# A change to a kernel

A Trainium2 kernel in raw Bass. Each change is traced through the code before it is run; then its result is given, and at the end why.

## The inputs

The reference program's inputs, by name, type and shape:

~~~text
x: float32 [64, 128, 256]
adj: int32 [64, 128, 128]
L0_gnn_ln1_g: float32 [256]
L0_gnn_ln1_b: float32 [256]
L0_gnn_ln2_g: float32 [256]
L0_gnn_ln2_b: float32 [256]
L0_gnn_wq: float32 [256, 256]
L0_gnn_bq: float32 [256]
L0_gnn_wk: float32 [256, 256]
L0_gnn_bk: float32 [256]
L0_gnn_wv: float32 [256, 256]
L0_gnn_bv: float32 [256]
L0_gnn_wo: float32 [256, 256]
L0_gnn_bo: float32 [256]
L0_gnn_w1: float32 [256, 1024]
L0_gnn_b1: float32 [1024]
L0_gnn_w2: float32 [1024, 256]
L0_gnn_b2: float32 [256]
L1_gnn_Wq: float32 [256, 256]
L1_gnn_Wk: float32 [256, 256]
L1_gnn_Wv: float32 [256, 256]
L1_gnn_Wo: float32 [256, 256]
L1_gnn_bo: float32 [256]
L1_gnn_gamma: float32 [256]
L1_gnn_beta: float32 [256]
~~~

## The kernel

This version passes the check below. Parts that the changes do not touch are left out, as marked.

~~~python
import concourse.bass as bass
from concourse import mybir
from contextlib import ExitStack
GRAPHS, NODES, D = 64, 128, 256
HEADS = 8
HD = D // HEADS
HIDDEN = 4 * D
PER = 4
GROUPS = GRAPHS // PER + 1
TOK = PER * NODES
KT = D // 128
HT = HIDDEN // 128
# ... lines 13 to 21 left out
def size(g):
    return 2 if isinstance(g, int) and g in (0, GROUPS - 1) else PER
# ... lines 24 to 27 left out
def pair0(g):
    return 0 if isinstance(g, int) and g == 0 else 2 * g - 1
def ln0(g):
    return 0 if isinstance(g, int) and g == 0 else 13 * g - 6
def ln_end(g):
    return ln0(g) + 3 * size(g) + 1
def is_last(g):
    return isinstance(g, int) and g == GROUPS - 1
def toks(g):
    return slice(0, NODES * size(g))
def of_pair(q):
    return slice(2 * q, 2 * q + 2)
def build(nc, x, adj, ln1_g, ln1_b, ln2_g, ln2_b, wq, bq, wk, bk, wv, bv, wo, bo, w1, b1, w2, b2,
# ... lines 41 to 43 left out
    def group_of(t, inner, g):
        if isinstance(g, int) and g == 0:
            return t[0:2].rearrange(f"b {inner} -> n b {inner[-1]}")
        if isinstance(g, int) and g == GROUPS - 1:
            return t[GRAPHS - 2:GRAPHS].rearrange(f"b {inner} -> n b {inner[-1]}")
        return t[2:GRAPHS - 2].rearrange(f"(g b) {inner} -> g n b {inner[-1]}", b=PER)[g - 1]
    with ExitStack() as ctx:
        def sb(name, shape, dt=f32):
            return ctx.enter_context(nc.sbuf_tensor(name, shape, dt))
        def sem(name):
            return ctx.enter_context(nc.semaphore(name))
# ... lines 55 to 74 left out
        xs = sb("xs", [128, PER, D])
# ... lines 76 to 82 left out
        x_bo = sb("x_bo", [128, PER, D])
        nx = sb("nx", [128, PER, D])
        nxT = parts("nxT", [128, KT, TOK])
# ... lines 86 to 95 left out
        x1_b2 = sb("x1_b2", [128, PER, D])
        n2T = parts("n2T", [128, KT, TOK])
        hT = parts("hT", [128, HT, TOK])
        x2 = sb("x2", [128, PER, D])
# ... lines 100 to 102 left out
        vo = sb("vo", [128, PER, D])
        p1 = sb("p1", [128, PER, NODES])
        p1T = sb("p1T", [128, PER, NODES])
        neg_max1 = sb("neg_max1", [128, PER])
        sum1 = sb("sum1", [128, PER])
        rsum1 = sb("rsum1", [128, PER])
        y = sb("y", [128, PER, D])
        own = {"x2": xs[:, 0:2, :], "y": xs[:, 2:4, :], "x2T_f": qT, "x2T": nxT, "tT": kT, "vo": x_bo,
               "p1": adj_s, "p1T": bias0}
# ... lines 112 to 122 stand in the diff
        def home(n, g):
            return (own if is_last(g) else usual)[n]
        def flat(t):
            return t.rearrange("p t n -> p (t n)")
        def square(t):
            return flat(t).rearrange("p (t n) -> p t n", t=KT)
# ... lines 129 to 131 left out
        raw["wo"] = kT[:, :, 2 * NODES:]
        w1_raw = (flat(x2T_f[:, :, :]), flat(tT[:, :, :]))
# ... lines 134 to 136 left out
        lns = {n: dict(stats=sb(f"stats{n}", [128, PER, 6]), mv=sb(f"mv{n}", [128, PER, 2]),
                       ve=sb(f"ve{n}", [128, PER]), rstd=sb(f"rstd{n}", [128, PER])) for n in (1, 2, 3, 4)}
# ... lines 139 to 168 left out
        x0_load, x_load = sem("x0_load"), sem("x_load")
# ... lines 170 to 178 left out
        pe_nxT = sem("pe_nxT")
        pe_k, pe_q, pe_v = sem("pe_k"), sem("pe_q"), sem("pe_v")
        pe_s, pe_pT, pe_av, pe_wo = sem("pe_s"), sem("pe_pT"), sem("pe_av"), sem("pe_wo")
        pe_n2T = sem("pe_n2T")
        pe_up, pe_down = sem("pe_up"), sem("pe_down")
# ... lines 184 to 186 left out
        act_nxT = sem("act_nxT")
        act_k, act_q, act_v = sem("act_k"), sem("act_q"), sem("act_v")
        act_p, act_pT = sem("act_p"), sem("act_pT")
# ... lines 190 to 194 left out
        act_p1, act_p1T = sem("act_p1"), sem("act_p1T")
        ln_dve = {n: sem(f"ln{n}_dve") for n in (1, 2, 3)}
        dve_nxT = sem("dve_nxT")
# ... lines 198 to 203 stand in the diff
        dve_h = sem("dve_h")
        dve_x2 = sem("dve_x2")
        dve_x2T = sem("dve_x2T")
# ... lines 207 to 215 left out
        pool_xbo, pool_x1b, pool_x2b = sem("pool_xbo"), sem("pool_x1b"), sem("pool_x2b")
# ... lines 217 to 219 left out
        VECS_ALL, ROWS_ALL, L1_ALL = 16 * len(vectors), 16 * len(row_loads), 16 * 4
        END = ((GROUPS - 2, 0), (GROUPS - 2, 1), (GROUPS - 1, 0))
        block = ctx.enter_context(nc.Block())
# ... lines 223 to 231 stand in the diff
                sp.dma_start(adj_i[:, 0:size(g), :], group_of(adj, "n k", g)).then_inc(adj_load, 16)
            def load_weight(n, dst, src):
                sp.dma_start(dst, src.rearrange("(t p) n -> p t n", p=128)).then_inc(w_load[n], 16)
# ... lines 235 to 240 stand in the diff
                    sp.dma_start(parked[q].rearrange("r b j a x -> j (r b) a x")[:, :, a, :],
                                 pT[32 * a:32 * a + 32, :, :, :].rearrange("p r b x -> p (r b) x")).then_inc(park_store[q], 16)
            def load_blocks(g, q):
                for u in pairs(g):
                    sp.wait_ge(park_store[u], 64 * g - 64)
                sp.dma_start(pT_of[q][:, :, :, :].rearrange("p r a x -> p r (a x)"),
                             parked[q].rearrange("r b j a x -> (b j) r (a x)")).then_inc(park_load[q], 16)
            def load_row(dst, src, signal):
                sp.dma_start(dst[:, :], src.rearrange("(a d) -> a d", a=1).to_broadcast([128, D])).then_inc(signal, 16)
            sp.dma_start(x_bo[:, 0:2, :], group_of(x, "n d", 0)).then_inc(x0_load, 16)
            load_weight("wk", raw["wk"], wk)
            for n, src, k in vectors[4:]:
                sp.dma_start(vec_rows[first_col[n]:first_col[n] + k, :], src.rearrange("(t p) -> t p", p=128)).then_inc(vec_load, 16)
            for n, src in (("wq", wq), ("wv", wv)):
                load_weight(n, raw[n], src)
            load_adj(0)
            load_x(1)
            load_weight("wo", raw["wo"], wo)
            load_row(rows["bo"], bo, bo_load)
            for t in range(KT):
                sp.dma_start(w1_raw[t], w1[128 * t:128 * t + 128]).then_inc(w_load["w1"], 16)
            for n, src in (("wq1", wq1), ("wk1", wk1), ("wv1", wv1), ("wo1", wo1)):
                sp.dma_start(raw[n], src.rearrange("(t p) n -> p t n", p=128)).then_inc(w_load["l1"], 16)
            load_adj(1)
            for i in range(2):
                load_weight("w2", w2_raw[i], w2[HIDDEN // 2 * i:HIDDEN // 2 * (i + 1)])
            for dst, src in row_loads:
                load_row(dst, src, row_load)
            load_adj(2)
# ... lines 270 to 294 stand in the diff
                sp.dma_start(out[graph0(GROUPS - 2) + 2 * q:graph0(GROUPS - 2) + 2 * q + 2].rearrange("b n d -> n b d"),
                             y[:, of_pair(q), :]).then_inc(out_store, 16)
            for b in range(2):
                sp.wait_ge(dve_out, PER + b + 1)
                sp.dma_start(out[GRAPHS - 2 + b], home("y", GROUPS - 1)[:, b, :]).then_inc(out_store, 16)
            sp.wait_ge(out_store, 16 * (GROUPS + 2))
        @block.tensor
        def _(pe):
# ... lines 303 to 308 left out
            def both(p, *index):
                return [part[index] for part in p]
# ... lines 311 to 340 left out
            def shifts_up(part):
# ... lines 342 to 344 left out
                else:
                    pe.wait_ge(dve_nxT, 4)
# ... lines 347 to 355 left out
            def l1_transpose(i):
                pe.wait_ge(w_load["l1"], L1_ALL)
                pe.wait_ge(*((dve_nxT, 4), (act_k, 4), (dve_h, 4))[i])
# ... lines 359 to 376 left out
            def norm_transpose(g):
                if isinstance(g, int) and g == 2:
                    pe.wait_ge(dve_l1, 1)
                pe.wait_ge(ln_dve[1], ln_end(g))
                if not (isinstance(g, int) and g < 3):
                    pe.wait_ge(act_p, 4 * pair0(g))
                for t in range(KT):
                    for b in range(size(g)):
                        last = tr(bank[at("nx", g)[t]][:, nodes(b)], nx[:, b, 128 * t:128 * t + 128], ident[:, :])
                    last.then_inc(pe_nxT, 1)
            def project_k(g, m):
                if isinstance(g, int) and g <= 2:
                    if g == 1:
                        pe.wait_ge(dve_nxT, 4)
                        pe.wait_ge(dve_shift, 7 + m)
# ... lines 392 to 397 stand in the diff
                               t == 0, t == KT - 1)
                last.then_inc(pe_k, 1)
            def project_q(g, m):
                if isinstance(g, int) and g < 3:
                    if m == 0 or g == 2:
                        pe.wait_ge(act_k, 2 * g + m + 1)
                    elif g == 1:
                        pe.wait_ge(act_l1, 1)
                for t in range(KT):
                    last = mm3(bank[at("q", g)[m]][:, toks(g)], both(wq_p, ALL, t, nodes(m)), both(nxT, ALL, t, toks(g)),
                               t == 0, t == KT - 1)
                last.then_inc(pe_q, 1)
            def project_v(g, q):
                if q == 0:
                    pe.wait_ge(dve_nxT, 2 * g + 2)
                if isinstance(g, int) and g == 1:
# ... lines 414 to 416 left out
                elif not (isinstance(g, int) and g < 3):
                    pe.wait_ge(*((dve_x1, pair0(g) - 1), (dve_vo, g - 2))[q])
# ... lines 419 to 422 left out
                last.then_inc(pe_v, 1)
            def scores(g, q):
# ... lines 425 to 427 left out
                if by_blocks(g):
                    if q == 1:
                        pe.wait_ge(act_p, 4 * pair0(g) + 4)
                    elif isinstance(g, int) and g == 2:
                        pe.wait_ge(dve_x1, pair0(g))
                elif q == 0:
                    pe.wait_ge(dve_x1, pair0(g))
# ... lines 435 to 437 left out
                for place in range(4):
                    b, t = 2 * q + place // 2, place % 2
                    for r in range(HPT):
                        part = slice(HD * r, HD * r + HD)
# ... lines 442 to 450 left out
            def attend(g, q):
                if by_blocks(g):
                    pe.wait_ge(park_load[q], 16 * g - 16)
                    if not is_last(g):
                        pe.wait_ge(dve_h, HT * g - HT + 7 + q)
# ... lines 456 to 484 left out
            def mlp_up(g, j, A):
                if j == 0:
                    pe.wait_ge(dve_n2T, 2 * g + 2)
                if is_last(g):
                    if j >= 4:
                        pe.wait_ge(dve_h, HT * g + j - 3)
                elif isinstance(g, int) and g == 0:
                    if j == 4:
                        pe.wait_ge(act_v, 2)
                    elif j == 6:
                        pe.wait_ge(dve_lo, SPLIT["qk1"])
                elif j == 2:
                    pe.wait_ge(dve_y, graph0(g) - 2 if not isinstance(g, int) or g > 1 else graph0(g))
                elif j == 3:
                    pe.wait_ge(dve_y, graph0(g))
                    if isinstance(g, int) and g == 1:
                        pe.wait_ge(act_v, pair0(g + 2))
                elif j >= 4:
                    pe.wait_ge(dve_h, HT * g + j - 3)
                for t in range(KT):
                    last = mm3(up_place(g, j), both(w1_p, ALL, t, nodes(j)), both(n2T, ALL, t, toks(g)),
                               t == 0, t == KT - 1)
                last.then_inc(pe_up, 1)
            def mlp_down(g, q, graphs=(0, 1)):
                if q == 0 and graphs[0] == 0:
                    pe.wait_ge(dve_h, HT * g + (7 if isinstance(g, int) and g == 0 else 5))
                for b in [2 * q + i for i in graphs]:
                    for i in range(HT):
                        j = hidden(g, i)
                        if b == 0:
                            pe.wait_ge(dve_h, HT * g + i + 1)
                        last = mm3(bank[at("down", g)[q]][:, row(b)], both(hT, ALL, j, nodes(b)), both(w2_p, ALL, j),
                                   i == 0, i == HT - 1)
                if graphs[-1] == 1:
                    last.then_inc(pe_down, 1)
            def last_down(g, b, tiles):
                if b == 0 and tiles[0] == 0:
                    pe.wait_ge(dve_h, HT * g + 5)
                for j in tiles:
                    if b == 0:
                        pe.wait_ge(dve_h, HT * g + j + 1)
                    last = mm3(bank[at("down", g)[b]][:, row(0)], both(hT, ALL, j, nodes(b)), both(w2_p, ALL, j),
                               j == 0, j == HT - 1)
                if tiles[-1] == HT - 1:
                    last.then_inc(pe_down, 1)
            def x2_transpose(g):
                pe.wait_ge(dve_x2, pair0(g) + (size(g) if is_last(g) else size(g) // 2))
# ... lines 532 to 555 left out
            def vo_project(g, q, P):
# ... lines 557 to 560 left out
                if P and q == 1:
                    pe.wait_ge(dve_x1, pair0(g + 1) + size(g + 1) // 2)
# ... lines 563 to 576 left out
            def attend1(g, q):
                if q == 0:
                    pe.wait_ge(act_p1T, g + 1)
                for b in (2 * q, 2 * q + 1):
                    last = mm(av1_place(g, b), home("p1T", g)[:, b, :], home("vo", g)[:, b, :], start=True, stop=True)
                    if is_last(g):
                        last.then_inc(pe_av1, 1)
                if not is_last(g):
                    last.then_inc(pe_av1, 1)
            def attend1_pairs(g):
                pe.wait_ge(act_vo, g + 1)
                if size(g) > 2:
                    pe.wait_ge(dve_vo, g)
# ... lines 590 to 600 stand in the diff
                project_q(gp, 1)
                attend(ga, 0)
                attend(ga, 1)
                scores(gp, 0)
                mlp_down(gb, 0)
                mlp_down(gb, 1, (0,))
                if size(gp) > 2:
                    scores(gp, 1)
                mlp_down(gb, 1, (1,))
                out_project(ga, 0)
                x2_transpose(gb)
                out_project(ga, 1)
                project_v(gp, 0)
                t_project(gb)
                vo_project(gb, 0, True)
                scores1(gb)
                vo_project(gb, 1, True)
                n2_transpose(ga, True)
                p1_transpose(gb)
                if size(gp) > 2:
                    project_v(gp, 1)
                pe.wait_ge(act_vo, gb + 1)
                attend1(gb, 0)
                pe.wait_ge(dve_vo, gb)
                if size(gp) > 2:
                    pe.wait_ge(act_v, pair0(gp) + 2)
                attend1(gb, 1)
            def first_turn():
# ... lines 629 to 636 left out
                pe.wait_ge(dve_x1, 2)
# ... lines 638 to 738 left out
            pe.wait_ge(dve_nxT, 2)
# ... lines 740 to 775 left out
        def _(act):
# ... lines 777 to 779 left out
            def identity(dst, src, **kw):
                return run(dst, src, ACT.Identity, **kw)
# ... lines 782 to 802 left out
                act.wait_ge(pe_l1, 1 + i)
                run(l1_T[n], bank[l1_bank[i]][:, :].rearrange("p (c d) -> p c d", c=KT), ACT.Identity).then_inc(act_l1, 1)
            def nxT_copy(g):
# ... lines 806 to 811 stand in the diff
                    act.wait_ge(pe_s, pair0(g))
                    if isinstance(g, int) and g == 1:
                        act.wait_ge(dve_wo, 1)
                run(kT[:, t, toks(g)], bank[at("k", g)[t]][:, toks(g)], ACT.Identity, bias=cols["bk"][:, t:t + 1]).then_inc(act_k, 1)
            def q_copy(g, t):
                act.wait_ge(pe_q, 2 * g + t + 1)
                run(qT[:, t, toks(g)], bank[at("q", g)[t]][:, toks(g)], ACT.Identity, bias=cols["bq"][:, t:t + 1]).then_inc(act_q, 1)
            def v_copy(g, q):
                act.wait_ge(pe_v, pair0(g) + q + 1)
                act.wait_ge(pe_av, pair0(g) - 1 if q == 0 and not (isinstance(g, int) and g < 2) else pair0(g))
                identity(v[:, of_pair(q), :, :],
                         bank[at("v", g)[q]][:, :].rearrange("p (b h d) -> p b h d", b=2, h=HEADS)).then_inc(act_v, 1)
            def exps(g, q, r):
# ... lines 825 to 830 left out
                for place in range(4):
                    scored, part = bank[r][:, NODES * place:NODES * place + NODES], p_s[:, r, place, :]
# ... lines 833 to 835 left out
                last.then_inc(act_p, 1)
# ... lines 837 to 842 left out
            def attn_high(g, q):
                act.wait_ge(pe_av, pair0(g) + q + 1)
                act.wait_ge(pe_wo, pair0(g))
                identity(avT_of[q][0], bank[at("av", g)[q]][:, :].rearrange("p (h n) -> p h n", h=4)).then_inc(act_attn, 1)
            def n2T_copy(g):
                for t in range(KT):
                    act.wait_ge(pe_n2T, 2 * g + t + 1)
                    identity(n2T[0][:, t, toks(g)], bank[at("n2", g)[t]][:, toks(g)]).then_inc(act_n2T, 1)
            def gelu(g, i):
# ... lines 852 to 856 left out
                else:
                    act.wait_ge(pe_up, HT * g + j + 1)
                h = up_place(g, j)
                run(h, h, ACT.Gelu, bias=cols["b1"][:, j:j + 1]).then_inc(act_h, 1)
                act.wait_ge(act_h, HT * g + i + 1)
                act.wait_ge(pe_down, pair0(g))
                identity(hT[0][:, j, toks(g)], h).then_inc(act_h_hi, 1)
            def x2T_copy(g, tiles=range(KT)):
                for t in tiles:
                    act.wait_ge(pe_x2T, 2 * g + t + 1)
                    identity(home("x2T_f", g)[:, t, toks(g)], bank[at("x2", g)[t]][:, toks(g)]).then_inc(act_x2T, 1)
            def x2T_high(g, tiles=range(KT)):
                for t in tiles:
                    act.wait_ge(act_x2T, 2 * g + t + 1)
                    identity(home("x2T", g)[0][:, t, toks(g)], home("x2T_f", g)[:, t, toks(g)]).then_inc(act_x2T_hi, 1)
            def last_x2T(g):
                for t in range(KT):
                    act.wait_ge(pe_x2T, 2 * g + t + 1)
                    identity(home("x2T", g)[0][:, t, toks(g)], bank[at("x2", g)[t]][:, toks(g)]).then_inc(act_x2T_hi, 1)
                for t in range(KT):
                    act.wait_ge(dve_x2T, 2 * g + t + 1)
                    identity(home("x2T_f", g)[:, t, toks(g)], bank[at("x2", g)[t]][:, toks(g)]).then_inc(act_x2T, 1)
            def t_copy(g):
                act.wait_ge(pe_t, 2 * g + 1)
                run(home("tT", g)[:, 0, toks(g)], bank[at("t", g)[0]][:, toks(g)], ACT.Identity).then_inc(act_t, 1)
# ... lines 882 to 891 left out
            def p1T_copy(g):
                act.wait_ge(pe_p1T, g + 1)
                run(home("p1T", g)[:, 0:size(g), :], bank[at("p1", g)][:, toks(g)].rearrange("p (b n) -> p b n", b=size(g)),
                    ACT.Identity).then_inc(act_p1T, 1)
# ... lines 896 to 905 stand in the diff
                run(probe[:, :], minus_half[:, 0:1], ACT.Exp)
                q_copy(gp, 0)
                q_copy(gp, 1)
                attn_high(ga, 0)
                attn_high(ga, 1)
                for r in range(HPT):
                    exps(gp, 0, r)
                if whole:
                    exps(gp, 1, 0)
                    exps(gp, 1, 1)
                for t in range(KT):
                    x2T_copy(gb, (t,))
                    x2T_high(gb, (t,))
                if whole:
                    exps(gp, 1, 2)
                    exps(gp, 1, 3)
                v_copy(gp, 0)
                t_copy(gb)
                vo_copy(gb)
                exps1(gb)
                n2T_copy(ga)
                p1T_copy(gb)
                if whole:
                    v_copy(gp, 1)
# ... lines 930 to 1069 left out
        def _(dve):
            V = nc.vector
            V.memset(minus_half[:, :], -0.5).then_inc(dve_half, 1)
# ... lines 1073 to 1077 left out
            def shifts_kq():
                dve.wait_ge(pe_shift, 1)
                V.tensor_tensor(cols["bk"], bank[2][:, 0:KT], cols["bk"], ALU.add).then_inc(dve_shift, 1)
                V.tensor_tensor(cols["bq"], bank[2][:, KT:2 * KT], cols["bq"], ALU.add).then_inc(dve_shift, 1)
                dve.wait_ge(dve_shift, 3)
                V.tensor_scalar(cols["bq"], cols["bq"], SCALE0, None, ALU.mult).then_inc(dve_shift, 1)
            def shift_v():
                dve.wait_ge(pe_shift, 2)
                V.tensor_tensor(cols["bv"], bank[5][:, 0:KT], cols["bv"], ALU.add).then_inc(dve_shift, 1)
                dve.wait_ge(dve_shift, 5)
                dve.wait_ge(dve_lo, SPLIT["wq"])
                V.tensor_copy(bv_cols, cols["bv"][:, :, None].to_broadcast([128, KT, 128])).then_inc(dve_shift, 1)
            def shift_bo():
                dve.wait_ge(pe_shift, 3)
                dve.wait_ge(bo_load, 16)
                V.tensor_tensor(rows["bo"][:, :], bank[5][:, 0:D], rows["bo"][:, :], ALU.add).then_inc(dve_shift, 1)
            def shifts_up(part):
                dve.wait_ge(pe_shift, 4 + part)
                first, last = UP_PARTS[part]
                V.tensor_tensor(cols["b1"][:, first:last], bank[up_shift_bank[part]][:, first:last],
                                cols["b1"][:, first:last], ALU.add).then_inc(dve_shift, 1)
# ... lines 1099 to 1113 left out
            def l1_copy(i, n):
                dve.wait_ge(pe_l1, 1 + i)
                V.tensor_copy(l1_T[n], bank[l1_bank[i]][:, :].rearrange("p (c d) -> p c d", c=KT)).then_inc(dve_l1, 1)
# ... lines 1117 to 1120 left out
            def sums(n, g, src, graphs):
                for b in graphs:
                    V.bn_stats(ln_of(n, g)["stats"][:, b, :], src[:, b, :]).then_inc(ln_dve[n], 1)
            def moments(n, g):
                t, s, k = ln_of(n, g), ln_dve[n], size(g)
                dve.wait_ge(s, ln0(g) + k)
                dve.sem_inc(stand_dve, 1)
                for b in range(k):
                    V.bn_aggr(t["mv"][:, b, :], t["stats"][:, b, :]).then_inc(s, 1)
                dve.wait_ge(s, ln0(g) + 2 * k)
                dve.wait_ge(ln_pool[n], g)
                V.tensor_scalar(t["ve"][:, 0:k], t["mv"][:, 0:k, 1], EPS, None, ALU.add).then_inc(s, 1)
            def normed(n, g, src, dst):
                t, s = ln_of(n, g), ln_dve[n]
                dve.wait_ge(ln_pool[n], g + 1)
                dve.sem_inc(stand_dve, 1)
                for b in range(size(g)):
                    V.tensor_scalar(dst[:, b, :], src[:, b, :], t["mv"][:, b, 0:1], t["rstd"][:, b:b + 1],
                                    ALU.subtract, ALU.mult).then_inc(s, 1)
            def x_of(g):
                return x_bo if isinstance(g, int) and g == 0 else xs
            def sums1(g):
                if isinstance(g, int) and g == 0:
                    dve.wait_ge(x0_load, 16)
                else:
# ... lines 1146 to 1157 stand in the diff
                if q == 0 and r == 0:
                    dve.wait_ge(pool_bias, g + 1)
                    if not by_blocks(g):
                        dve.wait_ge(pe_av, pair0(g))
                dve.sem_inc(stand_dve, 1)
                for place in range(4):
                    scored = bank[r][:, NODES * place:NODES * place + NODES]
                    last = V.tensor_tensor_reduce(
                        scored if by_blocks(g) else p_s[:, r, place, :], scored,
                        bias0[:, 2 * q + place // 2, :], -1.0, -3.0 * MASKED, ALU.add, ALU.min, neg_max[:, r, place:place + 1])
                last.then_inc(dve_s, 1)
            def inverse(g, q, r):
                dve.wait_ge(act_p, 4 * (pair0(g) + q) + r + 1)
                V.reciprocal(rsum[:, r, :], psum[:, r, :]).then_inc(dve_r, 1)
            def divided(g, q, r):
# ... lines 1173 to 1175 left out
                V.tensor_tensor(p_s[:, r, :, :], bank[r][:, :].rearrange("p (h n) -> p h n", h=4),
                                rsum[:, r, :, None].to_broadcast([128, 4, NODES]), ALU.mult).then_inc(dve_p, 1)
# ... lines 1178 to 1186 left out
            def pT_copy(g, q, r):
                dve.wait_ge(pe_pT, 4 * (pair0(g) + q) + r + 1)
                V.tensor_copy(pT_of[q][:, r, :, :], bank[r][:, :].rearrange("p (h n) -> p h n", h=4)).then_inc(dve_pT, 1)
# ... lines 1190 to 1196 left out
            def residual1(g, q, B):
                dve.wait_ge(pe_wo, pair0(g) + q + 1)
                if q == 0:
                    dve.wait_ge(pool_xbo, g + 1)
                    if B:
                        dve.wait_ge(pool_x1b, g)
                V.tensor_tensor(x1[:, of_pair(q), :], bank[at("wo", g)[q]][:, :].rearrange("p (b d) -> p b d", b=2),
                                x_bo[:, of_pair(q), :], ALU.add).then_inc(dve_x1, 1)
            def sums2(g, q):
                dve.wait_ge(dve_x1, pair0(g) + q + 1)
# ... lines 1207 to 1212 stand in the diff
                    dve.wait_ge(act_n2T, 2 * g + t + 1)
                    low(n2T[1][:, t, toks(g)], bank[at("n2", g)[t]][:, toks(g)], n2T[0][:, t, toks(g)]).then_inc(dve_n2T, 1)
            def h_low(g, i):
                j = hidden(g, i)
                dve.wait_ge(act_h_hi, HT * g + i + 1)
                low(hT[1][:, j, toks(g)], up_place(g, j), hT[0][:, j, toks(g)]).then_inc(dve_h, 1)
            def last_residual2(g, b):
                dve.wait_ge(pe_down, pair0(g) + b + 1)
                if b == 0:
                    dve.wait_ge(pool_x1b, g + 1)
                V.tensor_tensor(home("x2", g)[:, b, :], bank[at("down", g)[b]][:, 0:D], x1_b2[:, b, :], ALU.add).then_inc(dve_x2, 1)
            def residual2(g, q):
                dve.wait_ge(pe_down, pair0(g) + q + 1)
# ... lines 1226 to 1228 left out
                V.tensor_tensor(home("x2", g)[:, of_pair(q), :], bank[at("down", g)[q]][:, :].rearrange("p (b d) -> p b d", b=2),
                                x1_b2[:, of_pair(q), :], ALU.add).then_inc(dve_x2, 1)
            def x2T_low(g):
                for t in range(KT):
                    dve.wait_ge(act_x2T_hi, 2 * g + t + 1)
                    x_p = home("x2T", g)
                    low(x_p[1][:, t, toks(g)], bank[at("x2", g)[t]][:, toks(g)], x_p[0][:, t, toks(g)]).then_inc(dve_x2T, 1)
            def t_copy(g):
                dve.wait_ge(pe_t, 2 * g + 2)
                V.tensor_copy(home("tT", g)[:, 1, toks(g)], bank[at("t", g)[1]][:, toks(g)]).then_inc(dve_t, 1)
# ... lines 1239 to 1246 left out
            def vo_copy(g, q=1):
                dve.wait_ge(pe_vo, pair0(g) + q + 1)
                V.tensor_copy(vo[:, of_pair(q), :], bank[at("vo", g)[q]][:, :].rearrange("p (b d) -> p b d", b=2)).then_inc(dve_vo, 1)
            def inverse_sums1(g):
                dve.wait_ge(act_p1, graph0(g) + size(g))
                V.reciprocal(rsum1[:, 0:size(g)], sum1[:, 0:size(g)]).then_inc(dve_r1, 1)
            def residual3(g, q):
# ... lines 1254 to 1260 left out
                for b in (2 * q, 2 * q + 1):
                    if is_last(g):
                        dve.wait_ge(pe_av1, pair0(g) + b + 1)
                    V.scalar_tensor_tensor(out=home("y", g)[:, b, :], in0=av1_place(g, b),
                                           scalar=rsum1[:, b:b + 1], in1=home("x2", g)[:, b, :],
                                           op0=ALU.mult, op1=ALU.add).then_inc(dve_y, 1)
# ... lines 1267 to 1272 left out
            def end_sums(u):
# ... lines 1274 to 1276 left out
                for b in (2 * q, 2 * q + 1):
                    V.bn_stats(ln_of(3, g)["stats"][:, b, :], home("y", g)[:, b, :]).then_inc(end_dve, 1)
            def end_moments(u):
# ... lines 1280 to 1282 left out
                dve.wait_ge(ln_pool[3], GROUPS - 2)
                dve.sem_inc(stand_dve, 1)
                for b in (2 * q, 2 * q + 1):
                    V.bn_aggr(t["mv"][:, b, :], t["stats"][:, b, :]).then_inc(end_dve, 1)
                dve.wait_ge(end_dve, 7 * u + 4)
                V.tensor_scalar(t["ve"][:, of_pair(q)], t["mv"][:, of_pair(q), 1], EPS, None, ALU.add).then_inc(end_dve, 1)
            def end_gained(u):
# ... lines 1290 to 1292 left out
                for b in (2 * q, 2 * q + 1):
                    V.scalar_tensor_tensor(out=o[:, b, :], in0=o[:, b, :], scalar=t["mv"][:, b, 0:1], in1=rows["gamma"][:, :],
                                           op0=ALU.subtract, op1=ALU.mult).then_inc(end_dve, 1)
            def end_shifted(u):
                g, q = END[u]
                o, t = home("y", g), ln_of(3, g)
                dve.wait_ge(end_pool, u + 1)
                dve.wait_ge(end_dve, 7 * u + 7)
# ... lines 1301 to 1316 stand in the diff
                h_low(gb, 7)
                norm3(gc)
                attn_low(ga, 0)
# ... lines 1320 to 1414 left out
            def second_turn():
# ... lines 1416 to 1426 left out
                h_low(1, 3)
                moments(3, 0)
                h_low(1, 4)
                h_low(1, 5)
                norm3(0)
                h_low(1, 6)
                h_low(1, 7)
# ... lines 1434 to 1437 left out
                    inverse(2, 1, r)
                    if r:
                        blocks(2, 1, r - 1)
# ... lines 1441 to 1447 stand in the diff
                attn_low(2, 1)
                biased(3, 0, 0)
                residual1(2, 0, True)
# ... lines 1451 to 1458 left out
                moments(2, 2)
# ... lines 1460 to 1532 left out
            V.tensor_copy(vec_cols[:, :], bank[4][:, 0:COLS]).then_inc(dve_cols, 1)
            dve.wait_ge(dve_cols, 1)
            V.tensor_scalar(ln1_gs[:, :], cols["ln1_g"], SCALE0, None, ALU.mult).then_inc(dve_shift, 1)
# ... lines 1536 to 1562 left out
            moments(2, 0)
# ... lines 1564 to 1569 left out
                biased(1, 0, r)
            divided(1, 0, 0)
            low_w2(0)
            divided(1, 0, 1)
# ... lines 1574 to 1582 stand in the diff
            P = nc.gpsimd
            P.memset(ident[:, :], 0.0).then_inc(pool_ident, 1)
            pool.wait_ge(pool_ident, 1)
            P.affine_select(out=ident[:, :], in_=ident[:, :], compare_op=ALU.not_equal, fill=1.0, base=0,
                            pattern=[[-1, 128]], channel_multiplier=1).then_inc(pool_ident, 1)
            def row_of(n, k):
                return rows[n][:, None, :].to_broadcast([128, k, D])
            def rstd(n, g):
                k = size(g)
                pool.wait_ge(ln_dve[n], ln0(g) + 2 * k + 1)
                t = ln_of(n, g)
                P.tensor_tensor(t["rstd"][:, 0:k], t["ve"][:, 0:k], minus_half[:, 0:k], ALU.pow).then_inc(ln_pool[n], 1)
            def end_rstd(u):
# ... lines 1596 to 1598 left out
                P.tensor_tensor(t["rstd"][:, of_pair(q)], t["ve"][:, of_pair(q)], minus_half[:, of_pair(q)], ALU.pow).then_inc(end_pool, 1)
            def adjacency(g):
# ... lines 1601 to 1604 left out
                P.tensor_copy(adj_g[:, 0:k, :], adj_i[:, 0:k, :]).then_inc(pool_adj, 1)
                pool.wait_ge(pool_adj, g + 1)
                pool.sem_inc(stand_pool, 1)
                P.tensor_scalar(pen0[:, 0:k, :], adj_g[:, 0:k, :], 0.0, MASKED, ALU.is_le, ALU.mult).then_inc(pool_pen0, 1)
            def edges(g):
# ... lines 1610 to 1613 left out
                P.tensor_scalar(adj_s[:, 0:k, :], adj_g[:, 0:k, :], 0.1, None, ALU.mult).then_inc(pool_edge, 1)
                pool.wait_ge(pool_edge, 2 * g + 1)
                P.tensor_tensor(adj_s[:, 0:k, :], adj_s[:, 0:k, :], adj_g[:, 0:k, :], ALU.mult).then_inc(pool_edge, 1)
            def bias(g):
# ... lines 1618 to 1621 left out
                P.tensor_tensor(bias0[:, 0:k, :], adj_s[:, 0:k, :], pen0[:, 0:k, :], ALU.add).then_inc(pool_bias, 1)
            def mask1(g):
# ... lines 1624 to 1627 left out
                P.tensor_scalar(pen1[:, 0:k, :], adj_f[:, 0:k, :], 0.0, MASKED, ALU.is_equal, ALU.mult).then_inc(pool_pen1, 1)
            def move_up(g):
# ... lines 1630 to 1633 left out
                P.tensor_copy(adj_f[:, 0:k, :], adj_g[:, 0:k, :]).then_inc(pool_adj_f, 1)
            def first_x_plus_bo():
                pool.wait_ge(ln_dve[1], ln_end(0))
                pool.wait_ge(dve_shift, 7)
# ... lines 1638 to 1646 stand in the diff
                if isinstance(g, int) and g == 0:
                    pool.wait_ge(row_load, ROWS_ALL)
                    pool.wait_ge(pe_l1_mm, 1)
                else:
                    pool.wait_ge(dve_x2, pair0(g))
                P.tensor_tensor(x1_b2[:, 0:k, :], x1[:, 0:k, :], row_of("b2", k), ALU.add).then_inc(pool_x1b, 1)
            def x2_plus_bo(g):
# ... lines 1654 to 1656 left out
                P.tensor_tensor(x[:, 0:k, :], x[:, 0:k, :], row_of("bo1", k), ALU.add).then_inc(pool_x2b, 1)
            def gain(g, graphs):
                pool.wait_ge(ln_dve[3], ln_end(g) - size(g) + graphs)
                o = home("y", g)
                P.tensor_tensor(o[:, 0:graphs, :], o[:, 0:graphs, :], row_of("gamma", graphs), ALU.mult).then_inc(pool_out, 1)
            def offset(g, graphs):
                pool.wait_ge(pool_out, 2 * g + 1)
                o = home("y", g)
                P.tensor_tensor(o[:, 0:graphs, :], o[:, 0:graphs, :], row_of("beta", graphs), ALU.add).then_inc(pool_out, 1)
# ... lines 1666 to 1669 left out
            def first_turn():
                rstd(1, 2)
                pool.wait_ge(ln_dve[1], ln_end(2))
# ... lines 1673 to 1676 left out
                rstd(2, 1)
                pool.wait_ge(ln_dve[2], ln_end(1))
# ... lines 1679 to 1684 left out
            def second_turn():
                rstd(1, 3)
                pool.wait_ge(ln_dve[1], ln_end(3))
                adjacency(3)
                edges(3)
                rstd(3, 0)
                gain(0, 2)
                offset(0, 2)
# ... lines 1693 to 1698 stand in the diff
                rstd(2, 2)
                pool.wait_ge(ln_dve[2], ln_end(2))
                normal(3, 0, 2)
                normal(3, 0, 3)
                x_plus_bo(3)
                x1_plus_b2(2)
                mask1(2)
# ... lines 1706 to 1714 stand in the diff
                rstd(3, gc)
                gain(gc, size(gc))
                offset(gc, size(gc))
                for r in range(HPT):
                    normal(gp, 0, r)
                x2_plus_bo(gb)
                if size(gp) > 2:
                    for r in range(3):
                        normal(gp, 1, r)
                rstd(2, ga)
                pool.wait_ge(ln_dve[2], ln_end(ga))
                if size(gp) > 2:
                    normal(gp, 1, 3)
                x_plus_bo(gp)
                x1_plus_b2(ga)
                mask1(ga)
                move_up(gp)
            def last_turn(ga, gb, gc):
                rstd(3, gc)
                pool.wait_ge(ln_dve[3], ln_end(gc))
# ... lines 1735 to 1737 left out
                pool.wait_ge(ln_dve[2], ln_end(ga))
# ... lines 1739 to 1749 left out
            rstd(1, 1)
            pool.wait_ge(ln_dve[1], ln_end(1))
# ... lines 1752 to 1755 left out
            rstd(2, 0)
            pool.wait_ge(ln_dve[2], ln_end(0))
            x_plus_bo(1)
            mask1(0)
            move_up(1)
# ... lines 1761 to 1769 stand in the diff
        'L0_gnn_w2', 'L0_gnn_b2', 'L1_gnn_Wq', 'L1_gnn_Wk', 'L1_gnn_Wv', 'L1_gnn_Wo', 'L1_gnn_bo',
        'L1_gnn_gamma', 'L1_gnn_beta']
def kernel(**inputs):
# ... lines 1773 to 1778 left out
    for name in _INS:
        a = _np.ascontiguousarray(inputs[name])
        arrays[f"in_{name}"] = a
        args.append(nc.dram_tensor(f"in_{name}", a.shape, _mybir.dt.from_np(a.dtype), kind="ExternalInput").ap())
    args.append(nc.dram_tensor("out_0", (GRAPHS, NODES, D), _mybir.dt.float32, kind="ExternalOutput").ap())
# ... lines 1784 to 1786 left out
~~~

## The check

Each version is built for the chip and then run in the instruction-level simulator with its race detector on. The run must end, and the outputs must be finite and agree with the reference within bounds. A version can fail by a data race, a semaphore race, a deadlock, NaN or inf, wrong values, a read of memory that it has not written, or a refusal by the build. The simulator fills memory that was never written with NaN and refuses most reads of bytes that still belong to an earlier tile.

## Change 1, to the kernel above

~~~diff
--- before.py
+++ after.py
@@ -112,11 +112,21 @@
         usual = {"x2": x2, "y": y, "x2T_f": x2T_f, "x2T": x2T, "tT": tT, "vo": vo, "p1": p1, "p1T": p1T}
         pT_of = (pT, p_s)
         parked = nc.dram_tensor("parked", (2, HPT, NODES // 32, 32, NODES // 32, NODES), f32).ap()
+        parked_x = nc.dram_tensor("parked_x", (KT, 4, 32, NODES // 32, PER, 32), f32).ap()
+        parked_end = nc.dram_tensor("parked_end", (KT, 4, 32, NODES // 32, 2, 32), f32).ap()
+        def parked_of(g):
+            return parked_end if is_last(g) else parked_x
+        def nx_ahead(g):
+            return not (isinstance(g, int) and g < 4)
         def by_blocks(g):
             return not (isinstance(g, int) and g < 2)
         def pT_part(g, q, r, place):
             t = pT_of[q]
             return t[:, r, :, 32 * place:32 * place + 32] if by_blocks(g) else t[:, r, place, :]
+        def nx_landed(g, t):
+            return hT[0][:, 4 + t, toks(g)].bitcast(f32).rearrange("p (a b i) -> p b a i", a=4, b=size(g))
+        def nx_split(part, g, t):
+            return part[:, t, toks(g)].rearrange("p (b a i) -> p b a i", a=4, b=size(g))
         def blocks_done(g, q, r):
             return 4 * (pair0(g) - pair0(2) + q) + r + 1
         avT_of = ([a[:, :, :] for a in avT], [h[:, 0, :].rearrange("p (h n) -> p h n", h=4) for h in n2T])
@@ -198,6 +208,7 @@
         dve_s, dve_r, dve_p = sem("dve_s"), sem("dve_r"), sem("dve_p")
         pool_p = sem("pool_p")
         dve_blocks = sem("dve_blocks")
+        dve_xblocks, nx_store, nx_load, xbo_load = sem("dve_xblocks"), sem("nx_store"), sem("nx_load"), sem("xbo_load")
         park_store, park_load = [sem(f"park_store{q}") for q in range(2)], [sem(f"park_load{q}") for q in range(2)]
         dve_pT, dve_attn, dve_x1 = sem("dve_pT"), sem("dve_attn"), sem("dve_x1")
         dve_n2T = sem("dve_n2T")
@@ -223,9 +234,12 @@
         @block.sync
         def _(sp):
             def load_x(g):
-                if not (isinstance(g, int) and g <= 1):
+                if not (isinstance(g, int) and g <= 4):
+                    sp.wait_ge(dve_xblocks, 2 * g - 8)
+                elif g > 1:
                     sp.wait_ge(ln_dve[1], ln0(g))
-                    sp.wait_ge(pool_xbo, g)
+                    if g < 4:
+                        sp.wait_ge(pool_xbo, g)
                 sp.dma_start(xs[:, 0:size(g), :], group_of(x, "n d", g)).then_inc(x_load, 16)
             def load_adj(g):
                 sp.wait_ge(pool_bias, g)
@@ -235,6 +249,22 @@
             def store(g):
                 sp.wait_ge(pool_out, 2 * g + 2)
                 sp.dma_start(group_of(out, "n d", g), y[:, 0:size(g), :]).then_inc(out_store, 16)
+            def load_xbo(g):
+                sp.wait_ge(dve_x1, pair0(g))
+                sp.dma_start(x_bo[:, 0:size(g), :], group_of(x, "n d", g)).then_inc(xbo_load, 16)
+            def store_nx(g):
+                sp.wait_ge(dve_xblocks, 2 * g - 6)
+                if not (isinstance(g, int) and g == 4):
+                    sp.wait_ge(nx_load, 16 * g - 64)
+                for a in range(NODES // 32):
+                    sp.dma_start(parked_of(g).rearrange("t c j a b i -> j (t c) a (b i)")[:, :, a, :],
+                                 nx[32 * a:32 * a + 32, :, :].rearrange("p b d -> p (b d)")[:, 0:size(g) * D].rearrange(
+                                     "p (u x) -> p u x", u=KT * 4)).then_inc(nx_store, 16)
+            def load_nx(g):
+                sp.wait_ge(nx_store, 64 * g - 192)
+                sp.wait_ge(pe_down, pair0(g - 2))
+                sp.dma_start(hT[0][:, 4:6, toks(g)].bitcast(f32),
+                             parked_of(g).rearrange("t c j a b i -> (c j) t (a b i)")).then_inc(nx_load, 16)
             def store_blocks(g, q):
                 sp.wait_ge(dve_blocks, blocks_done(g, q, HPT - 1))
                 for a in range(NODES // 32):
@@ -270,25 +300,39 @@
             load_x(2)
             load_adj(3)
             load_x(3)
+            load_x(4)
             store_blocks(2, 0)
+            store(0)
+            load_adj(4)
             store_blocks(2, 1)
             for q in range(2):
                 load_blocks(2, q)
+            store_nx(4)
+            load_nx(4)
+            load_xbo(3)
+            for q in range(2):
+                store_blocks(3, q)
+            for q in range(2):
+                load_blocks(3, q)
             def turn(gp, gc):
                 if not is_last(gp):
+                    store_nx(gp + 1)
+                    if not is_last(gp + 1):
+                        load_x(gp + 2)
                     load_adj(gp + 1)
                 store(gc)
                 store_blocks(gp, 0)
                 if not is_last(gp):
-                    load_x(gp + 1)
+                    load_nx(gp + 1)
+                load_xbo(gp)
+                if not is_last(gp):
                     store_blocks(gp, 1)
                 for q in pairs(gp):
                     load_blocks(gp, q)
-            turn(3, 0)
-            with sp.Fori(3, GROUPS - 3) as g:
+            with sp.Fori(3, GROUPS - 4) as g:
                 turn(g + 1, g - 2)
-            turn(GROUPS - 2, GROUPS - 5)
-            turn(GROUPS - 1, GROUPS - 4)
+            for g in range(GROUPS - 3, GROUPS):
+                turn(g, g - 3)
             store(GROUPS - 3)
             for q in range(2):
                 sp.wait_ge(dve_out, 2 * q + 2)
@@ -392,6 +436,8 @@
                     if g == 2 and m == 1:
                         pe.wait_ge(act_v, pair0(g) + 1)
                 elif m == 0:
+                    if nx_ahead(g):
+                        pe.wait_ge(act_p, 4 * pair0(g))
                     pe.wait_ge(dve_nxT, 2 * g + 2)
                 for t in range(KT):
                     last = mm3(bank[at("k", g)[m]][:, toks(g)], both(wk_p, ALL, t, nodes(m)), both(nxT, ALL, t, toks(g)),
@@ -590,11 +636,8 @@
                 for q in pairs(g):
                     attend1(g, q)
             def turn(gp, ga, gb):
-                for j in range(6):
+                for j in range(HT):
                     mlp_up(gb, j, True)
-                norm_transpose(gp)
-                mlp_up(gb, 6, True)
-                mlp_up(gb, 7, True)
                 project_k(gp, 0)
                 project_k(gp, 1)
                 project_q(gp, 0)
@@ -806,6 +849,11 @@
                 for t in range(KT):
                     act.wait_ge(pe_nxT, 2 * g + t + 1)
                     identity(nxT[0][:, t, toks(g)], bank[at("nx", g)[t]][:, toks(g)]).then_inc(act_nxT, 1)
+            def nx_high(g):
+                act.wait_ge(nx_load, 16 * g - 48)
+                act.wait_ge(pe_v, pair0(g))
+                for t in range(KT):
+                    identity(nx_split(nxT[0], g, t), nx_landed(g, t)).then_inc(act_nxT, 1)
             def k_copy(g, t):
                 act.wait_ge(pe_k, 2 * g + t + 1)
                 if t == 0:
@@ -896,10 +944,11 @@
             def turn(gp, ga, gb):
                 whole = size(gp) > 2
                 run(probe[:, :], minus_half[:, 0:1], ACT.Gelu)
-                for j in range(5):
+                nx_high(gp)
+                for j in range(4):
                     gelu(gb, j)
-                nxT_copy(gp)
-                for j in range(5, HT):
+                act.wait_ge(dve_nxT, 2 * gp + 2)
+                for j in range(4, HT):
                     gelu(gb, j)
                 k_copy(gp, 0)
                 k_copy(gp, 1)
@@ -1146,12 +1195,30 @@
                     dve.wait_ge(x_load, 16 * g)
                 sums(1, g, x_of(g), range(size(g)))
             def norm1(g):
-                if not (isinstance(g, int) and g < 2):
+                if nx_ahead(g):
+                    normed(1, g, xs, xs)
+                    return
+                if not g < 2:
                     dve.wait_ge(pe_n2T, 2 * g - 2)
                 normed(1, g, x_of(g), nx)
+            def xblocks(g):
+                dve.wait_ge(ln_dve[1], ln_end(g))
+                if isinstance(g, int) and g == 4:
+                    dve.wait_ge(pe_nxT, 2 * g)
+                else:
+                    dve.wait_ge(pe_n2T, 2 * g - 4)
+                k = size(g)
+                turned = flat(nx[:, :, :])[:, 0:k * D].rearrange("p (t c b i) -> p t b c i", t=KT, c=4, b=k)
+                for t in range(KT):
+                    V.transpose(turned[:, t], xs[:, 0:k, 128 * t:128 * t + 128].rearrange(
+                        "p b (c j) -> p b c j", c=4)).then_inc(dve_xblocks, 1)
             def nxT_low(g):
                 for t in range(KT):
                     dve.wait_ge(act_nxT, 2 * g + t + 1)
+                    if nx_ahead(g):
+                        V.tensor_tensor(nx_split(nxT[1], g, t), nx_landed(g, t), nx_split(nxT[0], g, t).bitcast(f32),
+                                        ALU.subtract).then_inc(dve_nxT, 1)
+                        continue
                     low(nxT[1][:, t, toks(g)], bank[at("nx", g)[t]][:, toks(g)], nxT[0][:, t, toks(g)]).then_inc(dve_nxT, 1)
             def biased(g, q, r):
                 dve.wait_ge(pe_s, pair0(g) + q + 1)
@@ -1207,6 +1274,8 @@
                 dve.sem_inc(stand_dve, 1)
                 sums(2, g, x1, (2 * q, 2 * q + 1))
             def norm2(g):
+                if not (isinstance(g, int) and g < 2):
+                    dve.wait_ge(nx_store, 64 * (GROUPS - 4) if isinstance(g, int) and g > GROUPS - 3 else 64 * g - 64)
                 normed(2, g, x1, nx)
             def n2T_low(g):
                 for t in range(KT):
@@ -1301,16 +1370,22 @@
                 for b in (2 * q, 2 * q + 1):
                     V.scalar_tensor_tensor(out=o[:, b, :], in0=o[:, b, :], scalar=t["rstd"][:, b:b + 1], in1=rows["beta"][:, :],
                                            op0=ALU.mult, op1=ALU.add).then_inc(dve_out, 1)
-            def turn(gp, ga, gb, gc):
+            def turn(gp, ga, gb, gc, gn):
                 whole = size(gp) > 2
-                sums1(gp)
-                moments(1, gp)
+                nxT_low(gp)
+                if gn is not None:
+                    sums1(gn)
+                    moments(1, gn)
                 h_low(gb, 0)
-                norm1(gp)
-                for j in range(1, 5):
-                    h_low(gb, j)
+                h_low(gb, 1)
+                if gn is not None:
+                    norm1(gn)
+                h_low(gb, 2)
+                if gn is not None:
+                    xblocks(gn)
+                h_low(gb, 3)
+                h_low(gb, 4)
                 sums3(gc)
-                nxT_low(gp)
                 moments(3, gc)
                 h_low(gb, 5)
                 h_low(gb, 6)
@@ -1441,7 +1516,11 @@
                 nxT_low(3)
                 blocks(2, 1, 3)
                 residual2(1, 1)
+                sums1(4)
+                moments(1, 4)
                 x2T_low(1)
+                norm1(4)
+                xblocks(4)
                 t_copy(1)
                 biased1(1)
                 attn_low(2, 0)
@@ -1574,9 +1653,10 @@
             low_w2(1)
             first_turn()
             second_turn()
-            with dve.Fori(3, GROUPS - 2) as g:
-                turn(g + 1, g, g - 1, g - 2)
-            turn(GROUPS - 1, GROUPS - 2, GROUPS - 3, GROUPS - 4)
+            with dve.Fori(3, GROUPS - 3) as g:
+                turn(g + 1, g, g - 1, g - 2, g + 2)
+            turn(GROUPS - 2, GROUPS - 3, GROUPS - 4, GROUPS - 5, GROUPS - 1)
+            turn(GROUPS - 1, GROUPS - 2, GROUPS - 3, GROUPS - 4, None)
             last_turn(GROUPS - 1, GROUPS - 2, GROUPS - 3)
         @block.gpsimd
         def _(pool):
@@ -1638,9 +1718,13 @@
                 P.tensor_tensor(x_bo[:, 0:2, :], x_bo[:, 0:2, :], row_of("bo", 2), ALU.add).then_inc(pool_xbo, 1)
             def x_plus_bo(g):
                 k = size(g)
-                pool.wait_ge(x_load, 16 * g)
-                pool.wait_ge(dve_x1, pair0(g))
-                P.tensor_tensor(x_bo[:, 0:k, :], xs[:, 0:k, :], row_of("bo", k), ALU.add).then_inc(pool_xbo, 1)
+                if isinstance(g, int) and g < 3:
+                    pool.wait_ge(x_load, 16 * g)
+                    pool.wait_ge(dve_x1, pair0(g))
+                else:
+                    pool.wait_ge(xbo_load, 16 * g - 32)
+                x = xs if isinstance(g, int) and g < 3 else x_bo
+                P.tensor_tensor(x_bo[:, 0:k, :], x[:, 0:k, :], row_of("bo", k), ALU.add).then_inc(pool_xbo, 1)
             def x1_plus_b2(g):
                 k = size(g)
                 pool.wait_ge(dve_x1, pair0(g) + k // 2)
@@ -1693,6 +1777,8 @@
                 bias(3)
                 for r in range(HPT):
                     normal(2, 1, r)
+                rstd(1, 4)
+                pool.wait_ge(ln_dve[1], ln_end(4))
                 x2_plus_bo(1)
                 normal(3, 0, 0)
                 normal(3, 0, 1)
@@ -1706,9 +1792,10 @@
                 move_up(3)
                 for r in range(HPT):
                     normal(3, 1, r)
-            def turn(gp, ga, gb, gc):
-                rstd(1, gp)
-                pool.wait_ge(ln_dve[1], ln_end(gp))
+            def turn(gp, ga, gb, gc, gn):
+                if gn is not None:
+                    rstd(1, gn)
+                    pool.wait_ge(ln_dve[1], ln_end(gn))
                 adjacency(gp)
                 edges(gp)
                 bias(gp)
@@ -1761,9 +1848,10 @@
             x1_plus_b2(0)
             first_turn()
             second_turn()
-            with pool.Fori(3, GROUPS - 2) as g:
-                turn(g + 1, g, g - 1, g - 2)
-            turn(GROUPS - 1, GROUPS - 2, GROUPS - 3, GROUPS - 4)
+            with pool.Fori(3, GROUPS - 3) as g:
+                turn(g + 1, g, g - 1, g - 2, g + 2)
+            turn(GROUPS - 2, GROUPS - 3, GROUPS - 4, GROUPS - 5, GROUPS - 1)
+            turn(GROUPS - 1, GROUPS - 2, GROUPS - 3, GROUPS - 4, None)
             last_turn(GROUPS - 1, GROUPS - 2, GROUPS - 3)
 _INS = ['x', 'adj', 'L0_gnn_ln1_g', 'L0_gnn_ln1_b', 'L0_gnn_ln2_g', 'L0_gnn_ln2_b', 'L0_gnn_wq', 'L0_gnn_bq',
         'L0_gnn_wk', 'L0_gnn_bk', 'L0_gnn_wv', 'L0_gnn_bv', 'L0_gnn_wo', 'L0_gnn_bo', 'L0_gnn_w1', 'L0_gnn_b1',
~~~

### Trace

1. The diff in order.
- DRAM: `parked_x` (2,4,32,4,4,32) and `parked_end` (2,4,32,4,2,32). Helpers: `nx_ahead` (g>=4), `nx_landed` (an f32 view of `hT[0]` tiles 4 and 5), `nx_split`.
- Semaphores: `dve_xblocks`, `nx_store`, `nx_load`, `xbo_load`.
- SP: new waits in `load_x`; `load_xbo`, `store_nx`, `load_nx`; a new prologue and turn.
- PE: `project_k` waits on `act_p`; `norm_transpose` leaves the turn.
- ACT: `nx_high` replaces `nxT_copy`; the Gelu order changes.
- DVE: `norm1` in place on `xs`; `xblocks`; `nxT_low` from the landed tiles; `norm2` waits on `nx_store`; turn takes `gn`.
- Pool: `x_plus_bo` reads `x_bo` from g=3; `rstd(1, gn)` runs a group ahead.

2. Constants: GROUPS = 17, last g = 16. pair0(g) = 2g-1, and pair0(16) = 31. ln0(4) = 46, ln_end(4) = 59 = ln0(5). ln0(16) = 202.

3. `dve_xblocks` gains 2 per group from group 4, so it holds 2(g-3) after group g. `store_nx(g)` waits for 2g-6: 2 for g=4, which is exact. `load_x(g)` for g>=5 waits for 2g-8: g=5 gives 2, meaning the blocks of 4 are done and `xs` is free. For g=4, `load_x` waits for `ln_dve[1]` >= 46 = ln_end(3), so norm1(3) has read `xs`. Its `pool_xbo` wait is skipped; from g=3 Pool's `x_plus_bo` no longer reads `xs`. For load_x(3), pool_xbo >= 3 covers x_plus_bo(2). These close.

4. `nx_store` gains 4x16 = 64 per group: after group g it is 64(g-3). `load_nx(g)` waits for 64g-192, exact. `norm2(g)` waits for 64g-64 = 64(g-1). With ga = g the turn has gp = g+1 and gn = g+2, so by norm2(ga) the groups stored are up to gn = g+2, and 64(g+2-3) = 64(g-1). For norm2(2): 64, group 4. For norm2(3) in turn gp=4: 128, group 5. For g=14: 64·13 = 832, group 16. For g=15 and 16 the total is 64·13 = 64(GROUPS-4). Static 15 > GROUPS-3 = 14 gives 832, exact. norm2(2) lies in second_turn, where it must follow xblocks(4); residual1(2, ...) comes after xblocks(4) in the hunk, so it does.

5. Is the write of `nx` by `xblocks` ordered after its readers? `nx` is read by n2_transpose of the previous norm2. xblocks(g) waits for `pe_n2T` >= 2g-4. pe_n2T after n2_transpose(k) is 2k+2. For gn = 5: 6, meaning k = 2; norm2(2) was the last writer and norm2(3) comes later. For g=4: pe_nxT >= 8 covers norm_transpose(3), and norm2(1) was transposed before it, since the old norm1(3) needed pe_n2T >= 4. Closed.

6. Does the SP order deadlock? Turn gp=4: `store_nx(5)` waits for dve_xblocks 4, made in DVE turn gp=4, and for nx_load >= 16 (load_nx(4), in the prologue). load_nx(4) needs pe_down >= pair0(2) = 3, which is mlp_down(1) done; nxT_low(4) follows later. DVE turn 4 first runs `nxT_low(4)`, which needs act_nxT from nx_high(4), which needs nx_load 16 and pe_v >= 7 (project_v(3, ·) done). Pairs through group 3 number 7. All lie earlier.
After load_nx(4), SP runs load_xbo(3), which needs dve_x1 >= 5 = pair0(3), residual1(2) done; store_blocks(3, q); load_blocks(3, q), whose waits are met by second_turn. Then turn 4: store_nx(5), load_x(6) waiting for dve_xblocks 4, load_adj(5) waiting for pool_bias 5 = bias(4), done in Pool turn 4 early. Pool's adjacency(4) follows `rstd(1, 5)`, fed by sums1(5); x_load for 5 comes from load_x(5).

7. Who issues load_x(5)? The prologue issues load_x(2), (3), (4). The turn issues `load_x(gp + 2)`: gp = 4 gives load_x(6). The prologue shows `load_x(4)`, `store(0)`, `load_adj(4)`, `store_nx(4)`, `load_nx(4)`, `load_xbo(3)` and no load_x(5). The SP loop is `Fori(3, GROUPS - 4)` with `turn(g + 1, g - 2)`, so the first gp is 4. The old `turn(3, 0)` is gone.8. Can another increment feed `x_load`? Only `load_x` increments it in the printed lines. The prologue is printed whole between `load_adj(0)`, `load_x(1)` and the turn. Calls: 1, 2, 3, 4, then gp+2 = 6 to 16 for gp = 4 to 14. That is 15 loads for 16 groups; group 5 is missing.

9. The run at DVE turn(4, 3, 2, 1, 5): nxT_low(4), then `sums1(gn)` with gn = 5. Its line is `dve.wait_ge(x_load, 16 * g)`, a wait for 80. Completed loads give 4·16 = 64. The next issue is load_x(6) in SP turn 4, behind `store_nx(5)`, which waits for `dve_xblocks` >= 4. That comes from xblocks(5), behind sums1(5) on DVE. Even without store_nx, load_x(6) itself waits for 2·6-8 = 4. The cycle is closed: DVE waits on SP and SP waits on DVE. Pool stops in `rstd(1, 5)`, and PE and ACT stop once they need `dve_h` of group 2.

10. Could something fail earlier? `load_nx(4)` writes `hT[0]` tiles 4 and 5 after pe_down >= 3, so the PE readers of group 1 are done, and PE had waited for the `dve_h` of each tile. In the turn, ACT holds back gelu 4 onward by `dve_nxT` >= 2·gp+2, which ends the reads of the landed tiles. The high halves of tiles 0 to 3 are not touched.
`load_xbo(3)` waits for dve_x1 >= 5, the last read of `x_bo` for group 2; Pool's add waits for xbo_load >= 16·3-32 = 16, the first load. Closed.

11. Operands. `V.transpose` works on 32x32 blocks, which the Trainium skill's VectorE page gives as the engine's reach, SBUF to SBUF. Per t, the output is (t-slice) p b c i and the input p b c j, both k·4·32 elements. Stored rows (t c) of 128 elements (b i) for k=4: 8·128 = 1024 = 4·256. `parked_x` read as (c j) t (a b i) is 512 per t, matching toks. Shapes close. The left-out definition of `parts` decides whether the f32 bitcast of `hT[0]` is a same-size view; `.bitcast(f32)` of the high part is used with full token ranges, which needs 4-byte elements.

12. In place norm1(4): `normed(1, g, xs, xs)` reads and writes each element at the same place in one instruction; xblocks(4) waits for ln_end(4) = 59. Closed.

13. Weighing: the ordering of `nx`, `hT[0]` and `x_bo` holds up to group 4. The missing load for group 5 is certain on every schedule: `x_load` stays at 64 against a wait for 80, with SP held behind the same DVE stream. The forecast is a hang in the first looped turn.

Verdict before the run: it deadlocks (chance of passing: 4 in 100).

### Result

The version deadlocked.

~~~text
DeadlockException: Deadlock detected!
simulate(): machine quiescent with 23 timeline(s) still parked — deadlock:
  core 0 I-1493: parked on SemWait { wait: SyncWait { sync_type: semaphore, id: 184, ant_name: Some("dve_h"), wait_mode: sem_ge_reg, wait_value: None, wait_reg: Some("PE_tmp_1490") }, receive_overhead_ns: 29 }
  core 0 I-3198: parked on SemWait { wait: SyncWait { sync_type: semaphore, id: 137, ant_name: Some("pe_up"), wait_mode: sem_ge_reg, wait_value: None, wait_reg: Some("Activation_tmp_3195") }, receive_overhead_ns: 8 }
  core 0 I-4293: parked on SemWait { wait: SyncWait { sync_type: semaphore, id: 111, ant_name: Some("x_load"), wait_mode: sem_ge_reg, wait_value: None, wait_reg: Some("DVE_tmp_4290") }, receive_overhead_ns: 7 }
[cut]
~~~

## Trying a fix

Steps 7 to 9 found it: the parked `x_load` wait of `DVE_tmp_4290` matches `sums1(5)`, though its register value is not printed and the list is cut. The repair must issue `load_x(5)` before SP's first looped turn; after `store_nx(4)`, its `dve_xblocks` count already holds.

~~~diff
--- before.py
+++ after.py
@@ -309,4 +309,5 @@
                 load_blocks(2, q)
             store_nx(4)
+            load_x(5)
             load_nx(4)
             load_xbo(3)
~~~

`load_x(5)` waits for `dve_xblocks` 2, already required by `store_nx(4)`, so both reads of `xs` by `xblocks(4)` are over. `x_load` then reaches 80, and the turns load groups 6 to 16, ending at 256. The remaining risk is what the hang hid: bank reuse after the earlier `nxT_low`, which rests on left-out bank maps, and the untested last groups. The printed waits of the later turns close, so a pass is more likely. Chance of passing: 73 in 100.

The patched version passed the check.

The run confirms that the missing load was the fault and that the simulated run now reaches its end within bounds; it was not run on a chip. The patch cures the fault: `load_x(5)` brings the data as well as the count. It adds no wait beyond those already before it, since `store_nx(4)` needs the same `dve_xblocks` count, and gives up no part of the change. The left-out bank maps remain unread.

## Why change 1 failed

The deciding rule comes from the code: a wait is met only if enough increments can be issued without needing anything that the waiting stream does after that wait. Before the change, `turn(3, 0)` called `load_x(4)` and each later turn the next group, so no number was skipped. The Trainium skill's page on debugging hangs lists unsatisfiable semaphore waits as a cause, so a chip would hang too (not run).

The trace in hindsight. The forecast was right, by the true cause; steps 7 to 9 decided it.

One phrase in step 9 is false as to ACT: "PE and ACT stop once they need `dve_h` of group 2". The message parks ACT on `pe_up`; PE is the one that waits on `dve_h`; by the printed code that is `mlp_up(2, 4)`, for 8 · 2 + 4 - 3 = 17, though the message does not print the register's value.

Step 4 places `residual1(2, ...)` "in the hunk"; it stands in the printed kernel just after that hunk, so the order it claims holds. Step 6's "whose waits are met by second_turn" rests partly on left-out lines, and step 11 leaves `parts` open. The patched version passed with the same `bitcast` and `V.transpose` lines, so the check accepts them; that settles nothing about the chip.

To carry over. When a change alters how far ahead a loop prefetches, list every group number that the prologue and the loop load. Then, for each consumer's wait, count the increments that can be issued without needing anything that the consumer does after that wait; the total over the whole run is not enough, since here it is 15 · 16 = 240 against a wait for 80.
